# A change to a kernel

A Trainium2 kernel in raw Bass. Each change is traced through the code before it is run; then its result is given, and at the end why.

## The inputs

From the reference program:

~~~python
kernel_name = 'mk_conv_attn_hybrid_d4_conv_nhwc768_r4_2fae20'
~~~

The reference program's inputs, by name, type and shape:

~~~text
x: float32 [4, 16, 16, 192]
L0_conv_in_proj_w: float32 [192, 192]
L0_conv_conv_w: float32 [96, 1, 3, 3]
L0_conv_conv_b: float32 [96]
L0_conv_x_proj_w: float32 [4, 44, 96]
L0_conv_dt_projs_w: float32 [4, 96, 12]
L0_conv_dt_projs_b: float32 [4, 96]
L0_conv_A_logs: float32 [384, 16]
L0_conv_Ds: float32 [384]
L0_conv_out_norm_g: float32 [96]
L0_conv_out_norm_b: float32 [96]
L0_conv_out_proj_w: float32 [192, 96]
L1_conv_w_qkv: float32 [192, 576]
L1_conv_w_out: float32 [192, 192]
L2_attn_w_qkv: float32 [576, 192]
L2_attn_b_qkv: float32 [576]
L2_attn_w_proj: float32 [192, 192]
L2_attn_b_proj: float32 [192]
L2_attn_w_fc1: float32 [768, 192]
L2_attn_b_fc1: float32 [768]
L2_attn_w_fc2: float32 [192, 768]
L2_attn_b_fc2: float32 [192]
L2_attn_g1: float32 [192]
L2_attn_beta1: float32 [192]
L2_attn_g2: float32 [192]
L2_attn_beta2: float32 [192]
L2_attn_scales: float32 [13]
L2_ffn_gate_w: float32 [16, 192]
L2_ffn_w1: float32 [16, 512, 192]
L2_ffn_w2: float32 [16, 192, 512]
L2_ffn_w3: float32 [16, 512, 192]
L2_ffn_sw1: float32 [1024, 192]
L2_ffn_sw2: float32 [192, 1024]
L2_ffn_sw3: float32 [1024, 192]
L3_attn_w_qkv: float32 [192, 576]
L3_attn_b_qkv: float32 [576]
L3_attn_w_out: float32 [192, 192]
L3_attn_b_out: float32 [192]
L3_ffn_Wr: float32 [8, 192]
L3_ffn_Wi: float32 [8, 768, 192]
L3_ffn_bi: float32 [8, 768]
L3_ffn_Wo: float32 [8, 192, 768]
L3_ffn_bo: float32 [8, 192]
~~~

## The kernel

This version passes the check below. Parts that the changes do not touch are left out, as marked.

~~~python
import concourse.bass as bass
from concourse import mybir
from contextlib import ExitStack
import math
F32 = mybir.dt.float32
BF16 = mybir.dt.bfloat16
F16 = mybir.dt.float16
I16 = mybir.dt.int16
I32 = mybir.dt.int32
U32 = mybir.dt.uint32
ALU = mybir.AluOpType
ACT = mybir.ActivationFunctionType
# ... lines 13 to 17 left out
T = NB * L
C = 192
P = 128
CH = C // 2
NT = T // P
# ... lines 23 to 25 left out
class Ctx:
    def __init__(self, nc, stack):
        self.nc, self.stack, self.sems, self.hold = nc, stack, [], ExitStack()
    def sb(self, name, shape, dt=F32):
        return self.stack.enter_context(self.nc.sbuf_tensor(name, shape, dt))
    def ps(self, name, shape, dt=F32):
        return self.stack.enter_context(self.nc.psum_tensor(name, shape, dt))
    def sem(self, name):
        self.sems.append(self.hold.enter_context(self.nc.semaphore(name)))
        return self.sems[-1]
# ... lines 36 to 40 left out
    for s in K["last"].sems:
# ... lines 42 to 48 left out
        self.eng, self.sem, self.base, self.k = eng, sem, 0, 0
# ... lines 50 to 60 left out
    def __init__(self, ctx, pre, buffers=None):
        s = lambda n: ctx.sem(f"{pre}_{n}")
        self.stats, self.gmean, self.spread, self.gvar = s("gn_stats"), s("gn_gmean"), s("gn_spread"), s("gn_gvar")
        self.var, self.std, self.scale, self.out = s("gn_var"), s("gn_std"), s("gn_scale"), s("gn_out")
        sb = lambda n, sh: (buffers or ctx).sb(f"{pre}_{n}", sh)
# ... lines 66 to 72 left out
    def vector(self, v, src, dst, ps, ready, order=range(2 * NB)):
# ... lines 74 to 98 left out
    def tensor(self, pe, group, ps, ready=None):
# ... lines 100 to 109 left out
class LayerNorm:
    def __init__(self, ctx):
        self.stats, self.var, self.std, self.rstd, self.out = (
            ctx.sem(f"ln_{n}") for n in ("stats", "var", "std", "rstd", "out"))
# ... lines 114 to 117 left out
    def vector(self, v, use, src, dst, eps, ready=None):
# ... lines 119 to 132 left out
        for t in range(NT):
            v.tensor_scalar(dst[:, t, :], src[:, t, :], self.mv[:, t, 0:1], self.rs[:, t:t + 1],
                            ALU.subtract, ALU.mult).then_inc(self.out, 1)
# ... lines 136 to 145 left out
KD = 4
# ... lines 147 to 155 left out
def scan_layer(nc, const, X, D):
    with ExitStack() as stack:
        ctx = Ctx(nc, stack)
# ... lines 159 to 177 left out
        ps = ctx.ps("ps_l1", [P, 8, BANK])
        d_dram = nc.dram_tensor("scan_d", (KD, DI, T), F32, kind="Internal").ap()
        S = lambda n: ctx.sem(f"l1_{n}")
# ... lines 181 to 191 left out
        stored = [S(f"stored{k}") for k in range(KD)]
# ... lines 193 to 215 left out
        before = inner.sb("before_f", [P, P])
# ... lines 217 to 225 left out
        with nc.Block() as block:
            @block.sync
            def _(sp_):
                for h in range(2):
                    sp_.dma_start(xT[:, h, :], D["xT"][:, h, :]).then_inc(loaded_xT[h], 16)
                sp_.dma_start(group[:, :], D["group"]).then_inc(loaded_g, 16)
                for dst, src in ((w_in, "w_in"), (cw, "cw"), (cb, "cb"), (const["ident"], "ident"), (Dk, "Dk"), (gamma, "out_g"),
                                 (beta, "out_b")):
                    sp_.dma_start(dst[:], D[src]).then_inc(loaded_w, 16)
                for dst, src in ((wdt, "wdt"), (dtw, "dtw"), (dtb, "dtb"), (Alog, "Alog")):
                    sp_.dma_start(dst[:], D[src]).then_inc(loaded_p, 16)
                sp_.dma_start(qw["sc"][:], D["q_scales"].partition_broadcast(P)).then_inc(q_loaded, 16)
                for dst, src in ((wB, "wB"), (wC, "wC"), (before, "before"), (sel, "sel"), (selT, "selT"), (w_out, "w_out0")):
                    sp_.dma_start(dst[:], D[src]).then_inc(loaded_s, 16)
                sp_.dma_start(X[:, :, :], D["x"].rearrange("(t p) c -> p t c", p=P)).then_inc(loaded_s, 16)
# ... lines 241 to 246 stand in the diff
                pool.memset(pad[:], 0.0).then_inc(cleared, 1)
                pool.memset(const["all"][:, :], 1.0).then_inc(constants, 1)
# ... lines 249 to 251 left out
            def _(v):
# ... lines 253 to 256 left out
                v.tensor_copy(const["identb"][:, :], const["ident"][:, :]).then_inc(constants, 1)
                v.tensor_copy(const["identh"][:, :], const["ident"][:, :]).then_inc(constants, 1)
# ... lines 259 to 275 left out
                v.tensor_copy(const["before"][:, :], before[:, :]).then_inc(constants, 1)
            @block.scalar
            def _(act):
                gn.scalar(act)
                act.wait_ge(loaded_w, 112)
                for n in range(PTAPS):
                    at = TAPS - PTAPS + n
                    act.activation(diag[:, n, :], const["ident"][0:DI, 0:DI], ACT.Copy, scale=cw[:, at:at + 1]).then_inc(diagonal, 1)
# ... lines 284 to 291 left out
                act.activation(diag[:, PTAPS, :], const["ident"][0:DI, 0:DI], ACT.Copy, scale=Dsum[:, 0:1]).then_inc(diagonal, 1)
# ... lines 293 to 295 left out
                act.activation(zg[:, :], zs[:, :], ACT.Copy, scale=gamma[:, 0:1]).then_inc(gated, 1)
                act.activation(zb[:, :], zs[:, :], ACT.Copy, scale=beta[:, 0:1]).then_inc(gated, 1)
# ... lines 298 to 300 left out
                                   conv[:, half, :, :].rearrange("p (b r) w -> p b (r w)", b=2)[:, :, 0:L], ACT.Silu, bias=cb[:, 0:1]).then_inc(activated, 1)
            @block.tensor
            def _(pe):
                def idle(count):
                    for _ in range(count):
                        pe.matmul(ps[:, 5, 0:XW], const["zero"][:, 0:P], const["zero"][:, :], start=True, stop=True)
                pe.wait_ge(zeroed, 1)
                idle(20)
                gn.tensor(pe, group, ps[0:CH, 7, :], ready=lambda e: e.wait_ge(loaded_g, 16))
                pe.wait_ge(loaded_p, 64)
                for k in range(KD):
# ... lines 312 to 355 left out
        with nc.Block() as block:
            @block.sync
            def _(sync):
                def store(i):
                    sync.wait_ge(d_ready, i + 1)
                    sync.dma_start(d_dram[ORDER[i]], dd[:, i, :]).then_inc(stored[i], 16)
                def spread(n):
                    g = n % NG
                    if g == 0:
                        sync.wait_ge(stored[n // NG], 16)
# ... lines 366 to 368 left out
                    sync.dma_start(d_sp[:, n % NSP, :], rows.unsqueeze(0).broadcast_to([NS, CG, T])).then_inc(spread_d[n % NSP], 16)
# ... lines 370 to 391 left out
            def _(v):
# ... lines 393 to 400 left out
                for i in range(KD):
# ... lines 402 to 404 left out
                    v.scalar_tensor_tensor(ex[:, i % 2, :], dd[:, i, :], -1.0, ex[:, i % 2, :], ALU.add,
                                           ALU.subtract).then_inc(soft_vec, 1)
                    v.wait_ge(soft_vec, 3 * i + 2)
                    v.tensor_tensor(du[:, i, :], du[:, i, :], ex[:, i % 2, :], ALU.subtract).then_inc(soft_vec, 1)
# ... lines 409 to 465 left out
            def _(act):
# ... lines 467 to 491 left out
                def integer(w, i):
# ... lines 493 to 500 left out
                    act.activation(qw[q_weights[w][1]][:, :] if i == 3 else src, src, ACT.Identity if i in (0, 3) else ACT.Relu,
                                   scale=qw["rc"][0:parts, unit:unit + 1] if i == 0 else (1.0 if i == 1 else -1.0),
# ... lines 503 to 610 left out
HE = 16
# ... lines 612 to 615 left out
PAIR = 6 * HE
NG3 = NH // HG
VPAD = 3 * 32
def neighbour_layer(nc, K, X, D):
    with ExitStack() as stack:
        ctx = Ctx(nc, stack)
# ... lines 622 to 645 left out
        ps = ctx.ps("ps_l2", [P, 8, BANK])
        S = lambda n: ctx.sem(f"l2_{n}")
# ... lines 648 to 653 left out
        o_sb, bc, inverse, normed, o_proj, added = S("o_sb"), S("bc"), S("inverse"), S("normed"), S("o_proj"), S("added")
        v_hi, p_act, p_vec, p_low = S("v_hi"), S("p_act"), S("p_vec"), S("p_low")
        lift = ctx.sb("n_lift", [P, 1])
        QS = HE ** -0.5
# ... lines 658 to 664 left out
        with nc.Block() as block:
# ... lines 666 to 767 left out
            def _(act):
# ... lines 769 to 772 left out
                def take_high(i):
                    half, o = i // 4, ORDER[i % 4]
                    act.wait_ge(proj, i + 1)
                    act.activation(hi[:, o, half * BANK:(half + 1) * BANK], ps[0:CH, i if i < 4 else 2 + i % 2, :], ACT.Copy,
                                   scale=QS if o < 2 else 1.0).then_inc(high, 1)
# ... lines 778 to 980 left out
def quantised_layer(nc, K, X, D):
    with ExitStack() as stack:
        ctx = Ctx(nc, stack)
        sc, rc, wqk, wv, wp, w1, w2 = (K["q"][n] for n in ("sc", "rc", "wqk", "wv", "wp", "w1", "w2"))
        U = ctx.sb("q_U", [P, NT, C])
# ... lines 986 to 1028 left out
        ps = ctx.ps("ps_l3", [P, 8, BANK])
        S = lambda n: ctx.sem(f"l3_{n}")
# ... lines 1031 to 1035 left out
        taken, late_part, minus, unit = S("taken"), S("late_part"), S("minus"), S("unit")
# ... lines 1037 to 1039 left out
        prob, turned, turned_sb, summed, o_sb = S("prob"), S("turned"), S("turned_sb"), S("summed"), S("o_sb")
# ... lines 1041 to 1051 left out
        order = [(half, o) for half in range(NHALF) for o in range(6)]
        home = lambda n: n % 4 if n < 6 else LATE[n % 4]
        TURN = LAG + NH + 3
# ... lines 1055 to 1058 left out
        with nc.Block() as block:
# ... lines 1060 to 1065 left out
            def _(pool):
# ... lines 1067 to 1108 left out
                for h in range(HEADS):
# ... lines 1110 to 1126 left out
                    if h >= TURN + 4 and h < TURN + 4 + 2 * NH and (h - TURN - 4) % NH < 3:
                        b, part = divmod(h - TURN - 4, NH)
# ... lines 1129 to 1377 left out
            def _(act):
# ... lines 1379 to 1397 left out
                def shift(h):
# ... lines 1399 to 1401 left out
                    act.activation(lt[:, h % 2, :, :].rearrange("p q k -> p (q k)"), ps[:, h % 2, :], ACT.Identity,
                                   scale=kf[:, K_ATTN:K_ATTN + 1], bias=kf[:, K_CENTRE:K_CENTRE + 1]).then_inc(shifted, 1)
# ... lines 1404 to 1668 left out
CA = P
CB = C - CA
XS = 16.0
WS = 256.0
BS = 2 * P
XW = 3 * P
PARTS_X = 3
OVER = (2 * T - 2) // BS
SLOTS = (16 + OVER) * BS
class Block:
    def __init__(self, kind, arg, wset):
        self.kind, self.arg, self.wset = kind, arg, wset
def expert_layer(nc, K, X, D, ln, pre, use, routed, tiles, gated, R, out=None):
# ... lines 1682 to 1711 left out
    with ExitStack() as stack:
        ctx = Ctx(nc, stack)
        U = ctx.sb(f"{pre}_U", [P, NT, C])
        U16 = ctx.sb(f"{pre}_U16", [P, NT, XW], F16)
# ... lines 1716 to 1741 left out
        slot = ctx.sb(f"{pre}_slot", [P, 2 * NT], U32)
# ... lines 1743 to 1755 left out
        xg = [ctx.sb(f"{pre}_xg{a}", [P, 2, XW], F16) for a in range(3)]
# ... lines 1757 to 1761 left out
        o_sb = ctx.sb(f"{pre}_o", [P, 2, 2, C])
        got = ctx.sb(f"{pre}_got", [P, NT, 2, C])
        bo = ctx.sb(f"{pre}_bo", [routed, C])
        combT = ctx.sb(f"{pre}_combT", [routed, T])
        ps = ctx.ps(f"ps_{pre}", [P, 8, BANK])
        half_bank = lambda n: ps[:, n, 0:PARTS_X * P].bitcast(F16)
        S = lambda n: ctx.sem(f"{pre}_{n}")
# ... lines 1769 to 1771 left out
        x_in = [S(f"x_in{a}") for a in range(3)]
        stored = [S(f"stored{a}") for a in range(2)]
        row_hi, row_lo, dense_turned, dense_sb = S("row_hi"), S("row_lo"), S("dense_turned"), S("dense_sb")
        logits, route, route_act, top = S("logits"), S("route"), S("route_act"), S("top")
        picked, ranked, placed = S("picked"), S("ranked"), S("placed")
        scattered = [S(f"scattered{a}") for a in range(2)]
# ... lines 1778 to 1780 left out
        turned, turned_sb, up, activated, h_full, h_high, h_done, down, taken, added = (
            S("turned"), S("turned_sb"), S("up"), S("activated"), S("h_full"), S("h_high"), S("h_done"), S("down"),
            S("taken"), S("added"))
        gathered = [S(f"gathered{t}") for t in range(NT)]
# ... lines 1785 to 1791 left out
        with nc.Block() as block:
            @block.sync
            def _(sync):
                def load(w):
# ... lines 1796 to 1807 left out
                    sync.dma_start(st_a[a][:, :], D[f"{pre}_ua"][rows(CA), :]).then_inc(w_in[a], 16)
# ... lines 1809 to 1815 left out
                def load_rows(n):
                    if n == DIRECT:
                        for a in range(2):
                            sync.wait_ge(scattered[a], 16 * NT)
                    if n >= DIRECT + 3:
                        sync.wait_ge(turned, n - 2)
                    sync.dma_start(xg[n % 3][:, :, :], K["scratch_x"][n * BS:(n + 1) * BS, :].rearrange("(i p) c -> p i c", p=P)
                                   ).then_inc(x_in[n % 3], 16)
                def store(n):
                    sync.wait_ge(taken, n + 1)
                    sync.dma_start(K["scratch_y"][n * BS:(n + 1) * BS, :].rearrange("(i p) c -> p i c", p=P),
                                   o_sb[:, n % 2, :, :]).then_inc(stored[n % 2], 16)
# ... lines 1828 to 1836 left out
                for b in range(-2, STEPS + 2):
# ... lines 1838 to 1840 left out
                    if 0 <= b + 2 < STEPS and plan[b + 2].kind == "routed" and plan[b + 2].arg >= DIRECT:
                        load_rows(plan[b + 2].arg)
                    if 0 <= b - 2 < STEPS and plan[b - 2].kind == "routed":
                        store(plan[b - 2].arg)
# ... lines 1845 to 1853 left out
            def _(pool):
# ... lines 1855 to 1862 left out
                    src = h32[:, k % 3, :] if gated else act_out[:, k % 3, :]
                    pool.tensor_copy(h_hi[:, b % 2, q, :], src).then_inc(h_high, 1)
# ... lines 1865 to 1871 stand in the diff
                    if n >= 2:
                        pool.wait_ge(scattered[n % 2], 16 * (n // 2))
                    pool.indirect_dma_start(out=K["scratch_x"][:, :],
                                            out_offset=bass.IndirectOffsetOnAxis(ap=slot[:, n:n + 1], axis=0),
                                            in_=U16[:, t, :], in_offset=None).then_inc(scattered[n % 2], 16)
                def gather(t, j):
                    if t == 0 and j == 0:
                        for n in range(2):
                            pool.wait_ge(stored[n], 16 * ((ROUTED + 1 - n) // 2))
                    pool.indirect_dma_start(out=got[:, t, j, :], out_offset=None, in_=K["scratch_y"][:, :],
                                            in_offset=bass.IndirectOffsetOnAxis(ap=slot[:, j * NT + t:j * NT + t + 1], axis=0)
                                            ).then_inc(gathered[t], 16)
                moved = 0
                back = 0
                for k in range(EARLY, STEPS * PAIRS):
# ... lines 1887 to 1889 left out
                    while gated and k >= (STEPS - 1) * PAIRS and back < 3 * (k + 1 - (STEPS - 1) * PAIRS):
                        gather(back // 2, back % 2)
# ... lines 1892 to 1897 left out
            def _(v):
                step = Chain(v, route)
                ln.vector(v, use, X, U, 1e-5)
                for n in range(2):
                    at = slice(n * NT // 2, (n + 1) * NT // 2)
                    v.wait_ge(row_hi, 2 * n + 1)
                    v.scalar_tensor_tensor(U16[:, at, CA:2 * CA], U[:, at, 0:CA], XS, U16[:, at, 0:CA], ALU.mult, ALU.subtract).then_inc(row_lo, 1)
                    v.wait_ge(row_hi, 2 * n + 2)
                    v.scalar_tensor_tensor(U16[:, at, C + CA:2 * C], U[:, at, CA:C], XS, U16[:, at, 2 * CA:C + CA], ALU.mult, ALU.subtract).then_inc(row_lo, 1)
                v.wait_ge(gate_hi, 2)
                v.scalar_tensor_tensor(ga[:, 1, :], ga_f[:, :], WS, ga[:, 0, :], ALU.mult, ALU.subtract).then_inc(gate_sb, 1)
                v.scalar_tensor_tensor(gb[:, 1, :], gb_f[:, :], WS, gb[:, 0, :], ALU.mult, ALU.subtract).then_inc(gate_sb, 1)
# ... lines 1910 to 1912 left out
                def split_up(w):
                    a = w % 2
                    v.wait_ge(hi_ab, 2 * w + 1)
                    v.scalar_tensor_tensor(wa_lo[a][:, :], st_a[w % NST][:, :], WS, wa_hi[a][:, :], ALU.mult, ALU.subtract).then_inc(lo_ab, 1)
                    v.wait_ge(hi_ab, 2 * w + 2)
                    v.scalar_tensor_tensor(wb_lo[a][:, :], st_b[w % NST][:, :], WS, wb_hi[a][:, :], ALU.mult, ALU.subtract).then_inc(lo_ab, 1)
                def split_down(w):
                    a = w % 2
                    v.wait_ge(hi_d, w + 1)
                    v.scalar_tensor_tensor(wd_lo[a][:, :], st_d[w % NST][:, :], WS, wd_hi[a][:, :], ALU.mult, ALU.subtract).then_inc(lo_d, 1)
# ... lines 1923 to 1928 left out
                def low(k):
# ... lines 1930 to 1935 left out
                    v.tensor_tensor(h_lo[:, b % 2, q, :], src, h_hi[:, b % 2, q, :], ALU.subtract).then_inc(h_done, 1)
                def take_shared(b):
# ... lines 1938 to 1942 left out
                    v.scalar_tensor_tensor(X[:, 2 * q:2 * q + 2, :], ps[:, 6 + b % 2, :].rearrange("p (i c) -> p i c", i=2)[:, :, 0:C],
                                           1 / WS, X[:, 2 * q:2 * q + 2, :], ALU.mult, ALU.add).then_inc(added, 1)
# ... lines 1945 to 2061 left out
            def _(act):
# ... lines 2063 to 2104 left out
                def take(b):
# ... lines 2106 to 2109 left out
                    act.activation(o_sb[:, n % 2, :, :], ps[:, 6 + b % 2, :].rearrange("p (i c) -> p i c", i=2)[:, :, 0:C], ACT.Copy,
                                   scale=1 / WS).then_inc(taken, 1)
# ... lines 2112 to 2147 left out
            def _(pe):
# ... lines 2149 to 2169 left out
                def turn(b):
# ... lines 2171 to 2180 left out
                    pe.wait_ge(x_in[n % 3], 16 * ((n - DIRECT) // 3 + 1))
# ... lines 2182 to 2216 left out
                def down_block(b):
# ... lines 2218 to 2221 left out
                    if b >= 2:
                        if plan[b - 2].kind == "routed":
                            pe.wait_ge(taken, plan[b - 2].arg + 1)
# ... lines 2225 to 2277 left out
GU = GT * P
GD = GT * C
# ... lines 2280 to 2285 stand in the diff
        self.up_in = [ctx.sb(f"gw_up_in{a}", [P, 2, GU]) for a in range(2)]
        self.dn_in = [ctx.sb(f"gw_dn_in{a}", [P, GD]) for a in range(2)]
        self.w_in = [ctx.sem(f"gw_in{w}") for w in range(GE)]
        self.bias_in = ctx.sem("gw_bias_in")
        self.hi_done, self.lo_done = ctx.sem("gw_hi"), ctx.sem("gw_lo")
# ... lines 2291 to 2302 left out
    def load(self, sync, D, w):
# ... lines 2304 to 2306 left out
        sync.dma_start(a, D["g_ua"][w * CA:(w + 1) * CA, :]).then_inc(self.w_in[w], 16)
# ... lines 2308 to 2314 left out
    def high(self, act, n):
# ... lines 2316 to 2320 left out
        act.activation(hi, src, ACT.Copy, scale=WS).then_inc(self.hi_done, 1)
    def low(self, v, n):
        src, hi, lo = self.parts(n)
        v.wait_ge(self.hi_done, n + 1)
        v.scalar_tensor_tensor(lo, src, WS, hi, ALU.mult, ALU.subtract).then_inc(self.lo_done, 1)
def last_layer(nc, K, X, D, ln, use, R, out):
    NR = NT * GE
    UNIT = 1 / (XS * WS)
    EARLY = 2 * G_DIRECT
    with ExitStack() as stack:
        ctx = Ctx(nc, stack)
        front = ctx.sb("g_front", [P, 2 * NT * C])
# ... lines 2333 to 2339 stand in the diff
        gb = ctx.sb("g_gb", [2 * CB, 2, GE], F16)
        iota = ctx.sb("g_iota", [P, 16])
# ... lines 2342 to 2344 left out
        hot = ctx.sb("g_hot", [P, G_DIRECT, NT, P], F16)
        lg = ctx.sb("g_lg", [P, NT, GE])
        best = ctx.sb("g_best", [P, NT, 8])
        besti = ctx.sb("g_besti", [P, NT, 8], U32)
# ... lines 2349 to 2360 left out
        slot = ctx.sb("g_slot", [P, 2 * NT], U32)
# ... lines 2362 to 2367 left out
        xg = [ctx.sb(f"g_xg{a}", [P, XW], F16) for a in range(3)]
        xt = [ctx.sb(f"g_xt{a}", [P, PARTS_X, P], F16) for a in range(2)]
# ... lines 2370 to 2376 stand in the diff
        ps = ctx.ps("ps_g", [P, 8, BANK])
        half_bank = lambda n: ps[:, n, 0:PARTS_X * P].bitcast(F16)
        S = lambda n: ctx.sem(f"g_{n}")
# ... lines 2380 to 2386 stand in the diff
        scattered = [S(f"scattered{a}") for a in range(2)]
        comb_turned, comb_sb, bias_ps, bias_added = S("comb_turned"), S("comb_sb"), S("bias_ps"), S("bias_added")
        hot_ready, up_copied, early_high = S("hot_ready"), S("up_copied"), S("early_high")
        turned, turned_sb, up, activated, h_high, h_done, down, taken = (
            S("turned"), S("turned_sb"), S("up"), S("activated"), S("h_high"), S("h_done"), S("down"), S("taken"))
        gathered = [S(f"gathered{t}") for t in range(NT)]
        combined, out_done = S("combined"), S("out_done")
        counts = ps[:, 6, NR:NR + GE]
        with nc.Block() as block:
            @block.sync
            def _(sync):
                def load_rows(b):
                    if b == G_DIRECT:
                        for a in range(2):
# ... lines 2401 to 2407 stand in the diff
                        sync.wait_ge(R.lo_done, 3 * GE)
                    if d >= 3:
                        sync.wait_ge(down, GE + d - 2)
# ... lines 2411 to 2429 stand in the diff
                sync.wait_ge(out_done, 16 * NT)
            @block.gpsimd
            def _(pool):
                def scatter(n):
# ... lines 2434 to 2463 stand in the diff
                ln.vector(v, use, X, U, 1e-5)
# ... lines 2465 to 2473 stand in the diff
                for q in (1, 3):
                    v.wait_ge(dense_turned, q + 1)
                    v.tensor_copy(xd[:, q, :, :].rearrange("p a t -> p (a t)"), half_bank(q)).then_inc(dense_sb, 1)
                def low(k):
# ... lines 2478 to 2482 left out
                    v.tensor_tensor(h_lo[:, b % 2, g, :], act_out[:, k % 3, :], h_hi[:, b % 2, g, :], ALU.subtract).then_inc(h_done, 1)
# ... lines 2484 to 2486 left out
                def copy_up(d):
# ... lines 2488 to 2493 left out
                    expert = v.value_load(who[0:1, d:d + 1], min_val=0, max_val=GE - 1)
                    v.tensor_copy(late_up[d % 2], R.up[:, :, :, :].rearrange("p e a c -> p (e a c)")[:, ds(expert * (4 * GU), 4 * GU)]
# ... lines 2496 to 2501 stand in the diff
                for t in range(NT):
                    v.max(best[:, t, :], lg[:, t, :]).then_inc(top, 1)
# ... lines 2504 to 2509 left out
                grid = iota[:, 0:GE].unsqueeze(1).broadcast_to([P, NT, GE])
                for j in range(2):
                    step(v.tensor_tensor(pick[:, j, :, :], grid, bestf[:, :, j:j + 1].broadcast_to([P, NT, GE]), ALU.is_equal))
                v.tensor_tensor(both[:], pick[:, 0, :, :], pick[:, 1, :, :], ALU.add).then_inc(picked, 1)
                step(v.memset(ones[:, :], 1.0))
                step(v.tensor_tensor(wts[:, :, 1], best[:, :, 1], best[:, :, 0], ALU.subtract))
# ... lines 2516 to 2537 left out
                v.tensor_copy(slot[:, :], slotf[:].rearrange("p j t -> p (j t)")).then_inc(placed, 1)
# ... lines 2539 to 2546 left out
                for b in range(G_BLOCKS):
# ... lines 2548 to 2554 left out
                    if b + 3 < G_DIRECT:
                        one_hot(b + 3)
                low(2 * G_BLOCKS - 1)
                step(v.tensor_tensor(comb[:], pick[:, 0, :, :], wts[:, :, 0:1].broadcast_to([P, NT, GE]), ALU.mult))
                step(v.tensor_tensor(tmp[:, 0, :, :], pick[:, 1, :, :], wts[:, :, 1:2].broadcast_to([P, NT, GE]), ALU.mult))
# ... lines 2560 to 2563 left out
                for q in range(NT // 2):
                    v.wait_ge(bias_ps, q + 1)
                    v.tensor_tensor(X[:, 2 * q:2 * q + 2, :], X[:, 2 * q:2 * q + 2, :],
# ... lines 2567 to 2573 stand in the diff
                        v.scalar_tensor_tensor(X[:, t - 1, :], got[:, t - 1, 1, :], wts[:, t - 1, 1:2], X[:, t - 1, :], ALU.mult, ALU.add
                                               ).then_inc(combined, 1)
                v.wait_ge(combined, 2 * NT - 1)
                v.scalar_tensor_tensor(X[:, NT - 1, :], got[:, NT - 1, 1, :], wts[:, NT - 1, 1:2], X[:, NT - 1, :], ALU.mult, ALU.add
# ... lines 2578 to 2580 left out
            def _(act):
                ln.scalar(act, use)
                act.wait_ge(loaded, 96)
                act.activation(ga[:, 0, :], ga_f[:, :], ACT.Copy, scale=WS).then_inc(gate_hi, 1)
                act.activation(gb[:, 0, :], gb_f[:, :], ACT.Copy, scale=WS).then_inc(gate_hi, 1)
# ... lines 2586 to 2593 stand in the diff
                act.wait_ge(route, 6)
                act.activation(wts[:, :, 1], wts[:, :, 1], ACT.Exp).then_inc(route_act, 1)
                act.wait_ge(R.bias_in, 16)
# ... lines 2597 to 2599 left out
                def turn_rows(b):
                    act.wait_ge(turned, b + 1)
                    if b >= 2:
                        act.wait_ge(up, 2 * (b - 1))
                    src = ps[:, 4 + b % 2, 0:PARTS_X * P] if b < G_DIRECT else half_bank(4 + b % 2)[:, 0:PARTS_X * P]
# ... lines 2605 to 2613 stand in the diff
                        act.wait_ge(up_copied, 2 * (b - GE + 1))
                    for g in range(2):
# ... lines 2616 to 2619 left out
                        for i in range(3):
                            f = 3 * g + i
                            column = R.bias[:, b, f:f + 1] if b < GE else late_bias[:, (b - GE) % 2, f:f + 1]
                            act.activation(act_out[:, k % 3, i * P:(i + 1) * P], ps[:, k % 4, i * P:(i + 1) * P], ACT.Gelu, scale=UNIT,
# ... lines 2624 to 2629 left out
                    if b + 1 < G_BLOCKS:
# ... lines 2631 to 2633 left out
                take(G_BLOCKS - 1)
            @block.tensor
            def _(pe):
                keep_busy(pe, K, ps[:, 7, :], 15)
                for q in range(4):
                    pe.wait_ge(row_lo, 2 * (q // 2 + 1))
                    pe.wait_ge(row_hi, 2 * (q // 2 + 1))
# ... lines 2641 to 2647 stand in the diff
                for t in range(NT):
                    dst = ps[:, 6, t * GE:(t + 1) * GE]
                    rows = lambda part: xd[:, t // 2, part, (t % 2) * P:(t % 2 + 1) * P]
# ... lines 2651 to 2657 left out
                def turn(b):
                    if b >= 2:
                        pe.wait_ge(turned_sb, b - 1)
                    if b < G_DIRECT:
# ... lines 2662 to 2671 stand in the diff
                    mm.then_inc(turned, 1)
                def up_block(b):
# ... lines 2674 to 2695 left out
                def down_block(b):
# ... lines 2697 to 2702 left out
                    if b >= 2:
                        pe.wait_ge(taken, b - 1)
# ... lines 2705 to 2731 left out
                pe.wait_ge(activated, 6 * G_BLOCKS)
# ... lines 2733 to 2737 left out
                pe.wait_ge(turned_sb, G_BLOCKS)
# ... lines 2739 to 2744 left out
def attention_layer(nc, K, X, D, ln, tr, use, R):
    with ExitStack() as stack:
        ctx = Ctx(nc, stack)
        U = ctx.sb("a_U", [P, NT, C])
# ... lines 2749 to 2763 left out
        ps = ctx.ps("ps_l5", [P, 8, BANK])
        S = lambda n: ctx.sem(f"l5_{n}")
# ... lines 2766 to 2769 left out
        with nc.Block() as block:
# ... lines 2771 to 2782 left out
            def _(v):
# ... lines 2784 to 2786 left out
                v.tensor_tensor(X[:], X[:], rows[:, 1, :].unsqueeze(1).broadcast_to([P, NT, C]), ALU.add).then_inc(biased, 1)
# ... lines 2788 to 2790 left out
                for q in range(NT // 2):
                    v.wait_ge(vals, q + 1)
                    v.tensor_tensor(vt[:, 2 * q:2 * q + 2, :], ps[:, 4 + q, 0:2 * C].rearrange("p (a c) -> p a c", a=2),
                                    rows[:, 0, :].unsqueeze(1).broadcast_to([P, 2, C]), ALU.add).then_inc(v_sb, 1)
# ... lines 2795 to 2824 left out
            def _(act):
# ... lines 2826 to 2832 left out
                for o in range(4):
                    for half in range(NHALF):
                        n = 2 * o + half
                        act.wait_ge(proj, n + 1)
                        act.activation(qk[:, o, half * BANK:(half + 1) * BANK], ps[0:CH, n % 4, :], ACT.Identity,
                                       scale=C ** -0.5 if o < 2 else 1.0, bias=bqk[:, o:o + 1]).then_inc(evac, 1)
# ... lines 2839 to 2925 left out
def program(nc, D, out):
    with ExitStack() as stack:
        ctx = Ctx(nc, stack)
        X = ctx.sb("X", [P, NT, C])
        K = {"ident": ctx.sb("ident", [P, P]), "identb": ctx.sb("identb", [P, P], BF16), "identh": ctx.sb("identh", [P, P], F16),
# ... lines 2931 to 2936 stand in the diff
                   "w2": ctx.sb("q_w2", [P, FT * C], BF16), "quantised": ctx.sem("q_quantised")},
             "scratch_clear": ctx.sem("scratch_clear"), "zero": ctx.sb("zero", [P, XW], F16)}
        scan_layer(nc, K, X, D)
        if LAYERS > 1:
            neighbour_layer(nc, K, X, D)
        ln = LayerNorm(ctx)
        tr = Turned(ctx)
        if LAYERS > 2:
            quantised_layer(nc, K, X, D)
        R = LastWeights(ctx)
# ... lines 2947 to 2955 left out
def _layouts(i):
    import numpy as np
    g = lambda n: np.asarray(i[n])
    con = np.ascontiguousarray
# ... lines 2960 to 2985 left out
    row = np.arange(PAIR)
    head, part, e = row // (3 * HE), row // HE % 3, row % HE
    picks = []
    for at in range(3):
# ... lines 2990 to 2992 left out
    for at in range(3):
# ... lines 2994 to 2998 left out
    slot = np.arange(P)
# ... lines 3000 to 3036 left out
    o["a_rows"] = con(np.stack([bq[2 * C:], g("L3_attn_b_out")]))
# ... lines 3038 to 3044 left out
    o["iota"] = con(np.tile(np.arange(16, dtype=np.float32), (P, 1)))
    ch = np.arange(CH)
    p = np.arange(P)
    f = lambda a: con(a.astype(np.float32))
    o["group"] = f((ch[:, None] // 6 == ch[None, :] // 6) / np.float32(6))
    o["selT"] = f((ch[:, None, None] == CG * np.arange(NG)[None, :, None] + p[None, None, :] % CG).transpose(2, 1, 0))
    o["sel"] = f(ch[:, None, None] == CG * np.arange(NG)[None, :, None] + p[None, None, :] % CG)
    o["ident"] = f(np.eye(P))
# ... lines 3053 to 3058 stand in the diff
    i, j = np.divmod(np.arange(T) % L, HW)
    one = np.arange(HW)
    o["n_qmask"] = con((32768.0 * np.concatenate([one[:, None] == i[None, :], one[:, None] == j[None, :]])).astype(np.float16))
    o["n_kmask"] = con(np.where(np.concatenate([near[:, i], near[:, j]]), 0.0, -65504.0).astype(np.float16))
    return o
def kernel(**inputs):
# ... lines 3065 to 3069 left out
    D = {n: nc.dram_tensor(f"in_{n}", a.shape, mybir.dt.from_np(a.dtype), kind="ExternalInput").ap()
         for n, a in arrays.items()}
    out = nc.dram_tensor("out", (T, C), F32, kind="ExternalOutput").ap()
# ... lines 3073 to 3075 left out
~~~

## The check

Each version is built for the chip and then run in the instruction-level simulator with its race detector on. The run must end, and the outputs must be finite and agree with the reference within bounds. A version can fail by a data race, a semaphore race, a deadlock, NaN or inf, wrong values, a read of memory that it has not written, or a refusal by the build. The simulator fills memory that was never written with NaN and refuses most reads of bytes that still belong to an earlier tile.

## Change 1, to the kernel above

~~~diff
--- before.py
+++ after.py
@@ -241,6 +241,9 @@
                 sp_.wait_ge(zeroed, 1)
                 sp_.dma_start(const["scratch_x"].rearrange("(p n) c -> p n c", p=P),
                               const["zero"][:, :].unsqueeze(1).broadcast_to([P, SLOTS // P, XW])).then_inc(const["scratch_clear"], 16)
+                sp_.dma_start(const["scratch_g"][:, 0:XW].rearrange("(p n) c -> p n c", p=P),
+                              const["zero"][:, :].unsqueeze(1).broadcast_to([P, G_BLOCKS, XW])).then_inc(const["scratch_clear"], 16)
+                sp_.dma_start(const["scratch_g"][:, XW:GX], D["g_spare"]).then_inc(const["scratch_clear"], 16)
             @block.gpsimd
             def _(pool):
                 pool.memset(const["zero"][:, :], 0.0).then_inc(zeroed, 1)
@@ -1865,7 +1868,7 @@
                 def scatter(n):
                     j, t = divmod(n, NT)
                     if n == 0:
-                        pool.wait_ge(K["scratch_clear"], 16)
+                        pool.wait_ge(K["scratch_clear"], 48)
                         pool.wait_ge(row_lo, 4)
                         pool.wait_ge(row_hi, 4)
                         pool.wait_ge(placed, 1)
@@ -2280,6 +2283,7 @@
 G_OVER = (2 * T - 2) // P
 G_BLOCKS = GE + G_OVER
 G_DIRECT = 6
+GX = XW + 4
 G_TRIO = 3 * P
 class LastWeights:
     def __init__(self, ctx):
@@ -2333,7 +2337,8 @@
         U = front[:, 0:NT * C].rearrange("p (t c) -> p t c", c=C)
         xd = front[:, NT * C:2 * NT * C].bitcast(F16).rearrange("p (q a t) -> p q a t", q=4, a=PARTS_X)
         got = front[:, :].rearrange("p (t j c) -> p t j c", t=NT, j=2)
-        U16 = ctx.sb("g_U16", [P, NT, XW], F16)
+        U16 = ctx.sb("g_U16", [P, 2, NT, GX], F16)
+        row_of = ctx.sb("g_row_of", [P, G_BLOCKS, 2], F16)
         ga_f = ctx.sb("g_ga_f", [CA, GE])
         gb_f = ctx.sb("g_gb_f", [2 * CB, GE])
         ga = ctx.sb("g_ga", [CA, 2, GE], F16)
@@ -2370,7 +2375,7 @@
         act_out = ctx.sb("g_act", [P, 3, G_TRIO])
         h_hi = ctx.sb("g_h_hi", [P, 2, 2, G_TRIO], F16)
         h_lo = ctx.sb("g_h_lo", [P, 2, 2, G_TRIO], F16)
-        o_sb = ctx.sb("g_o", [P, 2, C])
+        o_sb = ctx.sb("g_o", [P, 3, C])
         warm = ctx.sb("g_warm", [P, 1])
         bo = ctx.sb("g_bo", [GE, C])
         combT = ctx.sb("g_combT", [GE, T])
@@ -2380,7 +2385,8 @@
         loaded, gate_hi, gate_sb = S("loaded"), S("gate_hi"), S("gate_sb")
         x_in = [S(f"x_in{a}") for a in range(3)]
         d_in = [S(f"d_in{a}") for a in range(3)]
-        stored = [S(f"stored{a}") for a in range(2)]
+        sent = [S(f"sent{a}") for a in range(3)]
+        named, second, direct_rows = S("named"), S("second"), S("direct_rows")
         row_hi, row_lo, dense_turned, dense_sb = S("row_hi"), S("row_lo"), S("dense_turned"), S("dense_sb")
         logits, route, route_act, top = S("logits"), S("route"), S("route_act"), S("top")
         picked, ranked, placed = S("picked"), S("ranked"), S("placed")
@@ -2401,7 +2407,11 @@
                             sync.wait_ge(scattered[a], 16 * NT)
                     if b >= G_DIRECT + 3:
                         sync.wait_ge(turned, b - 2)
-                    sync.dma_start(xg[b % 3][:, :], K["scratch_x"][b * P:(b + 1) * P, :]).then_inc(x_in[b % 3], 16)
+                    sync.dma_start(xg[b % 3][:, :], K["scratch_g"][b * P:(b + 1) * P, 0:XW]).then_inc(x_in[b % 3], 16)
+                    sync.dma_start(row_of[:, b, :], K["scratch_g"][b * P:(b + 1) * P, XW:XW + 2]).then_inc(x_in[b % 3], 16)
+                    if b == G_DIRECT:
+                        for d in range(G_DIRECT):
+                            sync.dma_start(row_of[:, d, :], K["scratch_g"][d * P:(d + 1) * P, XW:XW + 2]).then_inc(direct_rows, 16)
                 def load_down(d):
                     if d == 0:
                         sync.wait_ge(placed, 2)
@@ -2411,19 +2421,21 @@
                     expert = sync.value_load(who[0:1, d:d + 1], min_val=0, max_val=GE - 1)
                     sync.dma_start(late_dn[d % 3], R.dn[:, :, :, :].rearrange("p e a c -> p (e a c)")[:, ds(expert * (2 * GD), 2 * GD)]
                                    ).then_inc(d_in[d % 3], 16)
-                def store(b):
-                    sync.wait_ge(taken, b + 1)
-                    sync.dma_start(K["scratch_y"][b * P:(b + 1) * P, :], o_sb[:, b % 2, :]).then_inc(stored[b % 2], 16)
                 for dst, src in ((ga_f, "g_ga"), (gb_f, "g_gb"), (iota, "iota"), (first, "g_first"), (bo, "g_bo"), (slots1, "slots1")):
                     sync.dma_start(dst[:, :], D[src][:, 0:dst.shape[1]]).then_inc(loaded, 16)
+                for j in range(2):
+                    sync.dma_start(U16[:, j, :, XW:GX], D["g_rows"][:, j, :, :]).then_inc(named, 16)
                 clear_last(sync, K)
-                for b in range(-2, G_BLOCKS + 2):
+                for b in range(-2, G_BLOCKS):
                     if G_DIRECT <= b + 2 < G_BLOCKS:
                         load_rows(b + 2)
-                    if 0 <= b - 2:
-                        store(b - 2)
                     if 0 <= b + 2 - GE < G_OVER:
                         load_down(b + 2 - GE)
+                for a in range(3):
+                    sync.wait_ge(sent[a], 16 * ((G_BLOCKS + 2 - a) // 3))
+                for t in range(NT):
+                    sync.dma_start(got[:, t, :, :], K["scratch_o"][2 * t * P:2 * (t + 1) * P, :].rearrange("(p j) c -> p j c", j=2)
+                                   ).then_inc(gathered[t], 16)
                 for t in range(NT):
                     sync.wait_ge(combined, min(2 * t + 3, 2 * NT))
                     sync.dma_start(out[t * P:(t + 1) * P, :], X[:, t, :]).then_inc(out_done, 16)
@@ -2434,30 +2446,35 @@
                     j, t = divmod(n, NT)
                     if n >= 2:
                         pool.wait_ge(scattered[n % 2], 16 * (n // 2))
-                    pool.indirect_dma_start(out=K["scratch_x"][:, :],
+                    pool.indirect_dma_start(out=K["scratch_g"][:, :],
                                             out_offset=bass.IndirectOffsetOnAxis(ap=slot[:, n:n + 1], axis=0),
-                                            in_=U16[:, t, :], in_offset=None).then_inc(scattered[n % 2], 16)
-                def gather(t, j):
-                    pool.indirect_dma_start(out=got[:, t, j, :], out_offset=None, in_=K["scratch_y"][:, :],
-                                            in_offset=bass.IndirectOffsetOnAxis(ap=slot[:, j * NT + t:j * NT + t + 1], axis=0)
-                                            ).then_inc(gathered[t], 16)
-                pool.wait_ge(K["scratch_clear"], 16)
+                                            in_=U16[:, j, t, :], in_offset=None).then_inc(scattered[n % 2], 16)
+                def send(b):
+                    pool.wait_ge(taken, b + 1)
+                    if b == 0:
+                        pool.wait_ge(direct_rows, 16 * G_DIRECT)
+                    pool.indirect_dma_start(out=K["scratch_o"][:, :],
+                                            out_offset=bass.IndirectOffsetOnAxis(ap=row_of[:, b, :].bitcast(U32), axis=0),
+                                            in_=o_sb[:, b % 3, :], in_offset=None).then_inc(sent[b % 3], 16)
+                pool.wait_ge(K["scratch_clear"], 48)
                 pool.wait_ge(row_lo, 4)
                 pool.wait_ge(row_hi, 4)
                 pool.wait_ge(placed, 1)
+                pool.wait_ge(second, 1)
+                pool.wait_ge(named, 32)
                 for n in range(2 * NT):
                     scatter(n)
+                for b in range(G_DIRECT - 1):
+                    send(b)
                 for k in range(EARLY, 2 * G_BLOCKS):
                     b, g = divmod(k, 2)
                     pool.wait_ge(activated, 3 * k + 3)
                     if g == 0:
                         pool.wait_ge(down, b - 1)
                     pool.tensor_copy(h_hi[:, b % 2, g, :], act_out[:, k % 3, :]).then_inc(h_high, 1)
-                for n in range(2):
-                    pool.wait_ge(stored[n], 16 * ((G_BLOCKS + 1 - n) // 2))
-                for t in range(NT):
-                    for j in range(2):
-                        gather(t, j)
+                    if g == 1:
+                        send(b - 1)
+                send(G_BLOCKS - 1)
             @block.vector
             def _(v):
                 step = Chain(v, route)
@@ -2465,9 +2482,9 @@
                 for n in range(2):
                     at = slice(n * NT // 2, (n + 1) * NT // 2)
                     v.wait_ge(row_hi, 2 * n + 1)
-                    v.scalar_tensor_tensor(U16[:, at, CA:2 * CA], U[:, at, 0:CA], XS, U16[:, at, 0:CA], ALU.mult, ALU.subtract).then_inc(row_lo, 1)
+                    v.scalar_tensor_tensor(U16[:, 0, at, CA:2 * CA], U[:, at, 0:CA], XS, U16[:, 0, at, 0:CA], ALU.mult, ALU.subtract).then_inc(row_lo, 1)
                     v.wait_ge(row_hi, 2 * n + 2)
-                    v.scalar_tensor_tensor(U16[:, at, C + CA:2 * C], U[:, at, CA:C], XS, U16[:, at, 2 * CA:C + CA], ALU.mult, ALU.subtract).then_inc(row_lo, 1)
+                    v.scalar_tensor_tensor(U16[:, 0, at, C + CA:2 * C], U[:, at, CA:C], XS, U16[:, 0, at, 2 * CA:C + CA], ALU.mult, ALU.subtract).then_inc(row_lo, 1)
                 v.wait_ge(gate_hi, 2)
                 v.scalar_tensor_tensor(ga[:, 1, :], ga_f[:, :], WS, ga[:, 0, :], ALU.mult, ALU.subtract).then_inc(gate_sb, 1)
                 v.scalar_tensor_tensor(gb[:, 1, :], gb_f[:, :], WS, gb[:, 0, :], ALU.mult, ALU.subtract).then_inc(gate_sb, 1)
@@ -2496,6 +2513,7 @@
                                   ).then_inc(up_copied, 1)
                     v.tensor_copy(late_bias[:, d % 2, :], R.bias[:, :, :].rearrange("p e f -> p (e f)")[:, ds(expert * GT, GT)]
                                   ).then_inc(up_copied, 1)
+                v.tensor_copy(U16[:, 1, :, 0:XW], U16[:, 0, :, 0:XW]).then_inc(second, 1)
                 v.wait_ge(logits, 1)
                 lp = ps[:, 6, 0:NR].rearrange("p (t e) -> p t e", t=NT)
                 step(v.tensor_scalar(lg[:], lp, UNIT, None, ALU.mult))
@@ -2567,7 +2585,7 @@
                                     ps[:, 2 + q, 0:2 * C].rearrange("p (a c) -> p a c", a=2), ALU.add).then_inc(bias_added, 1)
                 v.wait_ge(bias_added, NT // 2)
                 for t in range(NT):
-                    v.wait_ge(gathered[t], 32)
+                    v.wait_ge(gathered[t], 16)
                     v.scalar_tensor_tensor(X[:, t, :], got[:, t, 0, :], wts[:, t, 0:1], X[:, t, :], ALU.mult, ALU.add).then_inc(combined, 1)
                     if t >= 1:
                         v.wait_ge(combined, 2 * t - 1 if t == 1 else 2 * t - 2)
@@ -2586,8 +2604,8 @@
                 for n in range(2):
                     at = slice(n * NT // 2, (n + 1) * NT // 2)
                     ln.done(act, use, (n + 1) * NT // 2 - 1)
-                    act.activation(U16[:, at, 0:CA], U[:, at, 0:CA], ACT.Copy, scale=XS).then_inc(row_hi, 1)
-                    act.activation(U16[:, at, 2 * CA:C + CA], U[:, at, CA:C], ACT.Copy, scale=XS).then_inc(row_hi, 1)
+                    act.activation(U16[:, 0, at, 0:CA], U[:, at, 0:CA], ACT.Copy, scale=XS).then_inc(row_hi, 1)
+                    act.activation(U16[:, 0, at, 2 * CA:C + CA], U[:, at, CA:C], ACT.Copy, scale=XS).then_inc(row_hi, 1)
                 for q in (0, 2):
                     act.wait_ge(dense_turned, q + 1)
                     act.activation(xd[:, q, :, :].rearrange("p a t -> p (a t)"), half_bank(q), ACT.Copy).then_inc(dense_sb, 1)
@@ -2605,9 +2623,9 @@
                     act.activation(xt[b % 2][:, :, :].rearrange("p a t -> p (a t)"), src, ACT.Copy).then_inc(turned_sb, 1)
                 def take(b):
                     act.wait_ge(down, b + 1)
-                    if b >= 2:
-                        act.wait_ge(stored[b % 2], 16 * (b // 2))
-                    act.activation(o_sb[:, b % 2, :], ps[:, 6 + b % 2, 0:C], ACT.Copy, scale=1 / WS).then_inc(taken, 1)
+                    if b >= 3:
+                        act.wait_ge(sent[b % 3], 16 * (b // 3))
+                    act.activation(o_sb[:, b % 3, :], ps[:, 6 + b % 2, 0:C], ACT.Copy, scale=1 / WS).then_inc(taken, 1)
                 turn_rows(0)
                 for b in range(G_BLOCKS):
                     if b >= GE:
@@ -2641,7 +2659,7 @@
                     for part in range(PARTS_X):
                         for i in range(2):
                             mm = pe.transpose(half_bank(q)[:, part * BS + i * P:part * BS + (i + 1) * P],
-                                              U16[:, 2 * q + i, part * P:(part + 1) * P], K["identh"][:, :])
+                                              U16[:, 0, 2 * q + i, part * P:(part + 1) * P], K["identh"][:, :])
                     mm.then_inc(dense_turned, 1)
                 pe.wait_ge(dense_sb, 4)
                 pe.wait_ge(gate_sb, 2)
@@ -2662,10 +2680,10 @@
                         pe.wait_ge(hot_ready, NT * (b + 1))
                         for part in range(PARTS_X):
                             for t in range(NT):
-                                mm = pe.matmul(ps[:, 4 + b % 2, part * P:(part + 1) * P], U16[:, t, part * P:(part + 1) * P],
+                                mm = pe.matmul(ps[:, 4 + b % 2, part * P:(part + 1) * P], U16[:, 0, t, part * P:(part + 1) * P],
                                                hot[:, b, t, :], start=(t == 0), stop=(t == NT - 1))
                     else:
-                        pe.wait_ge(x_in[b % 3], 16 * ((b - G_DIRECT) // 3 + 1))
+                        pe.wait_ge(x_in[b % 3], 32 * ((b - G_DIRECT) // 3 + 1))
                         for part in range(PARTS_X):
                             mm = pe.transpose(half_bank(4 + b % 2)[:, part * P:(part + 1) * P], xg[b % 3][:, part * P:(part + 1) * P],
                                               K["identh"][:, :])
@@ -2931,6 +2949,8 @@
              "before": ctx.sb("before", [P, P], BF16), "all": ctx.sb("all", [P, P], BF16),
              "scratch_x": nc.dram_tensor("scratch_x", (SLOTS, XW), F16, kind="Internal").ap(),
              "scratch_y": nc.dram_tensor("scratch_y", (SLOTS, C), F32, kind="Internal").ap(),
+             "scratch_g": nc.dram_tensor("scratch_g", (G_BLOCKS * P, GX), F16, kind="Internal").ap(),
+             "scratch_o": nc.dram_tensor("scratch_o", (2 * T + G_BLOCKS * P, C), F32, kind="Internal").ap(),
              "q": {"sc": ctx.sb("q_sc", [P, 13]), "rc": ctx.sb("q_rc", [P, 13]), "steps": ctx.sb("q_steps", [P, 4]),
                    "wqk": ctx.sb("q_wqk", [CH, 2 * 6 * P], BF16), "wv": ctx.sb("q_wv", [CH, 2 * C], BF16),
                    "wp": ctx.sb("q_wp", [CH, 2 * C]), "w1": ctx.sb("q_w1", [CH, 2 * FF], BF16),
@@ -3053,6 +3073,11 @@
     o["before"] = f(p[:, None] < p[None, :])
     o["slots1"] = con(np.tile(np.arange(1, BS + 1, dtype=np.float16), (P, 1)))
     o["g_first"] = con(np.tile(P * np.arange(GE, dtype=np.float32), (P, 1)))
+    row = 2 * (P * np.arange(NT, dtype=np.uint32)[None, :] + p.astype(np.uint32)[:, None])
+    row = np.stack([row, row + 1], axis=1)[..., None]
+    o["g_rows"] = con(np.concatenate([row, np.zeros_like(row)], axis=3)).view(np.float16)
+    row = 2 * T + np.arange(G_BLOCKS * P, dtype=np.uint32)
+    o["g_spare"] = con(np.stack([row, np.zeros_like(row)], axis=1)).view(np.float16)
     o["first"] = con(np.tile(BS * np.arange(16, dtype=np.float32), (P, 1)))
     start = np.clip(np.arange(HW) - HK // 2, 0, HW - HK)
     near = (np.arange(HW)[None, :] >= start[:, None]) & (np.arange(HW)[None, :] < start[:, None] + HK)
~~~

### Trace

**Step 1. The diff in order.**
- Scan sync: two more DMAs into `scratch_g`, both incrementing `scratch_clear`.
- Expert scatter: `scratch_clear` wait 16 to 48.
- `GX = XW + 4`.
- `U16` becomes `[P, 2, NT, GX]`; `row_of` is new; `o_sb` goes from 2 to 3 slots.
- `stored` goes; `sent[3]`, `named`, `second`, `direct_rows` come.
- `load_rows` reads `scratch_g` plus row numbers; `x_in` gets 32 per block.
- Sync loses `store`, gains the `named` loads and the final `got` loads.
- Pool: scatters carry GX columns, `send(b)` replaces the gathers.
- Vector: `U16` indices, the copy incrementing `second`, `gathered` wait 32 to 16.
- Scalar: `U16` indices, `take` over three slots and `sent`.
- PE: `U16` indices, `x_in` wait in units of 32.
- Program: `scratch_g`, `scratch_o`. Host: `g_rows`, `g_spare`.

**Step 2. Host arrays.** The loop over q in 0..3 with `2 * q + i` gives NT = 8, T = 1024. `row` is (P,8), stacked to (P,2,8,1), with zeros (P,2,8,2) u32, viewed as (P,2,8,4) fp16. `U16[:, j, :, XW:GX]` is (P,8,4), so shapes match. `g_spare` is (G_BLOCKS*P, 4), as is `scratch_g[:, XW:GX]`. With GE = 8, G_OVER = 2046//128 = 15, G_BLOCKS = 23, and the largest row number is 2048+2943 = 4991, below 0x7C00, so no fp16 half is a NaN pattern. Little-endian order puts the number in columns XW:XW+2, the two that `row_of` loads.

**Step 3. `scratch_clear`.** Are all waiters moved? Three DMAs give 48 and both printed pool waits ask 48. DMA completion is not FIFO, so only the full total serves, and that is what is waited. The zero source sits behind `sp_.wait_ge(zeroed, 1)`. The clear's shape `[P, G_BLOCKS, XW]` covers G_BLOCKS*P rows. Zero and spare columns are disjoint.

**Step 4. The copy `U16[:, 1, :, 0:XW] <- U16[:, 0, :, 0:XW]`.** It reads low parts that Vector itself wrote. The Trainium skill's VectorE page says DRAIN does not make a same-engine read-after-write safe, so is there a wait? No direct `row_lo` wait is printed. However, Vector earlier ran `v.wait_ge(dense_turned, q + 1)` with q = 3, value 4. PE issues its q = 3 transposes only after `pe.wait_ge(row_lo, 2 * (q // 2 + 1))`, value 4. Completion of all four low writes therefore precedes the copy. The high parts are ordered by `row_hi` 4. Both orders hold.

**Step 5. Scatters.** Pool waits `scratch_clear` 48, `row_lo` 4, `row_hi` 4, `placed` 1, `second` 1, `named` 32. The two `named` DMAs share a semaphore, and only the sum is awaited. Source `U16[:, j, t, :]` has 388 columns, equal to the `scratch_g` row. n = 0: j = 0, t = 0; n = 8: j = 1, t = 0; n = 15: waits scattered[1] >= 112. Each semaphore ends at 128 = 16*NT, which `load_rows(6)` asks. Slot bounds: overflow blocks number at most sum floor((c-1)/128) <= 15, so slots stay inside 23*128 rows even though `scratch_g` is smaller than `scratch_x`.

**Step 6. `x_in` at 32.** b = 6, 7, 8 use the three semaphores once. b = 9 shares with 6, but `sync.wait_ge(turned, 7)` requires turn(6), which waited 32 on x_in[0]. PE's b = 9 waits 64, and b = 22 (x_in[1]) waits 32*(16//3+1) = 192; its blocks are 7, 10, 13, 16, 19, 22, six of 32. No increment from a later pair can fill an earlier wait.

**Step 7. `row_of` before `send`.** For b >= 6, taken b+1 follows down(b), after turn(b), after both loads. For b < 6, `direct_rows` must reach 96; six loads give it, issued after the scatters landed. `row_of[:, b, :].bitcast(U32)` is two fp16 at byte offset 4b, one u32 per partition, the same form as `slot[:, n:n+1]`. The offset layout is sound.

**Step 8. `sent` and `o_sb`.** take(3) waits sent[0] >= 16, send(0). take(4) waits sent[1] >= 16; take(22) waits sent[1] >= 112, the seven sends 1..19. send(b+3) follows take(b+3), so two sends never overlap on one semaphore. Final counts: (25)//3 = 8, 24//3 = 8, 23//3 = 7, matching blocks 0..21, 1..22, 2..20.

**Step 9. Can pool block the pipeline?** Pool issues sends 0..4 before the copy for k = 12. send(0) needs load_rows(6); sync reaches it at b = 4 with no load before it that waits, except `clear_last`, whose body is left out. load_rows(6) needs only the scatters, already issued. send(4) needs take(4), which needs down(4) with k = 8, 9, and those high parts are not pool's (EARLY = 12). The trailing `take(G_BLOCKS - 1)` indicates take(b-1) in iteration b; the exact line is left out. Then k = 12, 13 are copied and send(5) waits taken 6, needing down(5), k = 10, 11, again early. Middle, b = 14: pool copies 28, 29, then send(13) waits taken 14, which depends on h_high through k = 27, already given. The act wait for take(13) is sent[1] >= 64, sends 1,4,7,10, issued earlier. Last: k = 45 copied, send(21), send(22). No cycle is visible.

**Step 10. Output rows.** Token t*P+p, choice j carries row 2(tP+p)+j. The read `(p j) c -> p j c` from 2tP returns row 2tP+2p+j, so values land right. Empty slots write distinct rows 2T+slot, inside `scratch_o`. Thus indices are unique in each scatter, as duplicates would lose writes, and rows below 2T are all written. Can sync read early? It waits every `sent` to its total.

**Step 11. `got` over `U` and `xd`.** The overlay's readers (high/low parts, PE logits) precede `placed`, hence scatters, sends and the final loads. One DMA per t gives 16, matching `v.wait_ge(gathered[t], 16)`. Vector's `wts` path is unchanged.

**Step 12. Removed waits and space.** `stored` waits protected `o_sb` and the gathers; `sent` now does both. Growth is 6272 + 768 + 92 bytes, about 7 KiB per partition. The total cannot be formed because allocations such as `late_bias` are left out. Semaphores grow by four; the total is also out of sight.

**Step 13. Weighing.** No fault was found. The riskiest new access is the Vector copy of its own low parts, closed by `pe.wait_ge(row_lo, 2 * (q // 2 + 1))` through `dense_turned`; next is `send(0)`, closed by `direct_rows` at 96. What remains is unseen space and the exact place of `take`. The forecast is that the version should pass.

Verdict before the run: it passes the check (chance of passing: 83 in 100).

### Result

The version passed the check. It also gave the right result on a Trainium2 chip.

## Why change 1 passed

A near version failed with a data race:

~~~text
RaceCondition: Single-core race (core 0)
WRITE(scratch_o) without proper synchronization with prior op WRITE(scratch_o) that updates g_sent2 to 48, but this WRITE only waited on g_sent2 >= 32 since its last clear or decrement (16 increments before that are not counted). Both are SDMA packets (numbered per (queue, engine) ring, over the whole run, in the order their producers registered them): prior is packets on SWDGE queue 0 (qPoolDynamic) engines 0,1,2,3,4,5,6,7,8,9,10,11,12,13,14,15 (#56 on engine 0); current is packets on SWDGE queue 0 (qPoolDynamic) engines 6,7,8,9,10,11,12,13,14,15 (#58 on engine 0): the two DMAs spray these by [cut]
[cut]
~~~

From that version to this one (the hunks that bear on the fault; 3 others are left out):

~~~diff
--- before.py
+++ after.py
@@ -241,7 +241,8 @@
                 sp_.wait_ge(zeroed, 1)
                 sp_.dma_start(const["scratch_x"].rearrange("(p n) c -> p n c", p=P),
-                              const["zero"][:, 0:XW].unsqueeze(1).broadcast_to([P, SLOTS // P, XW])).then_inc(const["scratch_clear"], 16)
-                sp_.dma_start(const["scratch_g"].rearrange("(p n) c -> p n c", p=P),
-                              const["zero"][:, :].unsqueeze(1).broadcast_to([P, G_BLOCKS, GX])).then_inc(const["scratch_clear"], 16)
+                              const["zero"][:, :].unsqueeze(1).broadcast_to([P, SLOTS // P, XW])).then_inc(const["scratch_clear"], 16)
+                sp_.dma_start(const["scratch_g"][:, 0:XW].rearrange("(p n) c -> p n c", p=P),
+                              const["zero"][:, :].unsqueeze(1).broadcast_to([P, G_BLOCKS, XW])).then_inc(const["scratch_clear"], 16)
+                sp_.dma_start(const["scratch_g"][:, XW:GX], D["g_spare"]).then_inc(const["scratch_clear"], 16)
             @block.gpsimd
             def _(pool):
@@ -2434,5 +2435,5 @@
                     sync.wait_ge(sent[a], 16 * ((G_BLOCKS + 2 - a) // 3))
                 for t in range(NT):
-                    sync.dma_start(got[:, t, :, :], K["scratch_o"][1 + 2 * t * P:1 + 2 * (t + 1) * P, :].rearrange("(p j) c -> p j c", j=2)
+                    sync.dma_start(got[:, t, :, :], K["scratch_o"][2 * t * P:2 * (t + 1) * P, :].rearrange("(p j) c -> p j c", j=2)
                                    ).then_inc(gathered[t], 16)
                 for t in range(NT):
@@ -2950,10 +2951,10 @@
              "scratch_y": nc.dram_tensor("scratch_y", (SLOTS, C), F32, kind="Internal").ap(),
              "scratch_g": nc.dram_tensor("scratch_g", (G_BLOCKS * P, GX), F16, kind="Internal").ap(),
-             "scratch_o": nc.dram_tensor("scratch_o", (2 * T + 1, C), F32, kind="Internal").ap(),
+             "scratch_o": nc.dram_tensor("scratch_o", (2 * T + G_BLOCKS * P, C), F32, kind="Internal").ap(),
              "q": {"sc": ctx.sb("q_sc", [P, 13]), "rc": ctx.sb("q_rc", [P, 13]), "steps": ctx.sb("q_steps", [P, 4]),
                    "wqk": ctx.sb("q_wqk", [CH, 2 * 6 * P], BF16), "wv": ctx.sb("q_wv", [CH, 2 * C], BF16),
                    "wp": ctx.sb("q_wp", [CH, 2 * C]), "w1": ctx.sb("q_w1", [CH, 2 * FF], BF16),
                    "w2": ctx.sb("q_w2", [P, FT * C], BF16), "quantised": ctx.sem("q_quantised")},
-             "scratch_clear": ctx.sem("scratch_clear"), "zero": ctx.sb("zero", [P, GX], F16)}
+             "scratch_clear": ctx.sem("scratch_clear"), "zero": ctx.sb("zero", [P, XW], F16)}
         scan_layer(nc, K, X, D)
         if LAYERS > 1:
@@ -3073,7 +3074,9 @@
     o["slots1"] = con(np.tile(np.arange(1, BS + 1, dtype=np.float16), (P, 1)))
     o["g_first"] = con(np.tile(P * np.arange(GE, dtype=np.float32), (P, 1)))
-    row = 1 + 2 * (P * np.arange(NT, dtype=np.uint32)[None, :] + p.astype(np.uint32)[:, None])
+    row = 2 * (P * np.arange(NT, dtype=np.uint32)[None, :] + p.astype(np.uint32)[:, None])
     row = np.stack([row, row + 1], axis=1)[..., None]
     o["g_rows"] = con(np.concatenate([row, np.zeros_like(row)], axis=3)).view(np.float16)
+    row = 2 * T + np.arange(G_BLOCKS * P, dtype=np.uint32)
+    o["g_spare"] = con(np.stack([row, np.zeros_like(row)], axis=1)).view(np.float16)
     o["first"] = con(np.tile(BS * np.arange(16, dtype=np.float32), (P, 1)))
     start = np.clip(np.arange(HW) - HK // 2, 0, HW - HK)
~~~

The place most easily broken is the pair of neighbouring sends. Each `send(b)` scatters 128 rows into `scratch_o`, and `take` waits only on `sent[b % 3]`, so sends of different semaphores can be in flight together. The code therefore needs their destination rows to be disjoint.

Filled slots carry distinct numbers `2 * (P * t + p) + j`. Unfilled slots keep what the clear left. `g_spare` now gives slot s the number `2 * T + s`, and `scratch_o` has `2 * T + G_BLOCKS * P` rows, so no row is named twice, within or across sends.

In the near version the clear zeroed all `GX` columns. Every empty slot named row 0, and token rows began at 1. The message shows the result: a write to `scratch_o` unordered with the write that takes `g_sent2` to 48, which is `send(8)`. The later write had only waited for 32; it is likely `send(9)` or `send(10)`, since `take(11)` waits for 48.

The rule comes from the message, and the DMA skill page agrees: the writes of two DMAs on one queue are not ordered by the queue. The near version's final loads start at row 1, so row 0 was never read.

The trace in hindsight. The forecast was right. Step 10 decided it with "Empty slots write distinct rows 2T+slot", but it drew only uniqueness "in each scatter". It did not say that sends on different semaphores overlap, which is the risk the near version met. Step 13 instead ranked the Vector copy as riskiest.

`GE = 8`, and with it 23 blocks and 4991, was assumed, since its value is not printed. Step 5's slot bound rests on routing lines left out, and step 9 on the unseen place of `take` and on `clear_last`. The pass settles for the simulator the open doubts on space, semaphore count and deadlock, and the chip run gave the right result.

To carry over. When a gather becomes scatters that run on rotating semaphores, check that destination rows are disjoint across all scatters in flight, including the rows named by empty or padding slots.
